# A change to a kernel

A Trainium2 kernel in raw Bass. Each change is traced through the code before it is run; then its result is given, and at the end why.

## The inputs

The reference program's inputs, by name, type and shape:

~~~text
L0_attn_x: float32 [8, 512, 128]
L0_attn_Wq: float32 [128, 128]
L0_attn_bq: float32 [128]
L0_attn_Wk: float32 [128, 128]
L0_attn_bk: float32 [128]
L0_attn_Wv: float32 [128, 128]
L0_attn_bv: float32 [128]
L0_attn_Wo: float32 [128, 128]
L0_attn_bo: float32 [128]
L0_ffn_gate_w: float32 [8, 128]
L0_ffn_gate_b: float32 [8]
L0_ffn_w1: float32 [8, 128, 176]
L0_ffn_b1: float32 [8, 176]
L0_ffn_w3: float32 [8, 128, 176]
L0_ffn_b3: float32 [8, 176]
L0_ffn_w2: float32 [8, 176, 128]
L0_ffn_b2: float32 [8, 128]
L0_ffn_sw1: float32 [128, 176]
L0_ffn_sb1: float32 [176]
L0_ffn_sw3: float32 [128, 176]
L0_ffn_sb3: float32 [176]
L0_ffn_sw2: float32 [176, 128]
L0_ffn_sb2: float32 [128]
L0_c: float32 [8, 128]
L0_wmod: float32 [128, 768]
~~~

## The kernel

This version passes the check below. Parts that the changes do not touch are left out, as marked.

~~~python
from contextlib import ExitStack
import concourse.bass as bass
from concourse import mybir
F32 = mybir.dt.float32
BF16 = mybir.dt.bfloat16
U32 = mybir.dt.uint32
ALU = mybir.AluOpType
ACT = mybir.ActivationFunctionType
AX_X = mybir.AxisListType.X
P = 128
B, N, D = 8, 512, 128
NH, DH, TOP = 16, 8, 32
NQ = N // P
E, HID = 8, 176
FT = -(-(E + 1) * HID // P)
SCALE = DH ** -0.5
EPS = 1e-5
MASKED = -1e30
TAKEN = -1e38
TILES = ((3, 0), (2, 512), (0, 896), (1, 1024))
# ... lines 21 to 29 stand in the diff
        return
    eng.wait_ge(sem, value)
def apart(eng, sem, value):
# ... lines 33 to 39 stand in the diff
            return ctx.enter_context(nc.sbuf_tensor(name, shape, dt))
        def ps(name, shape):
            return ctx.enter_context(nc.psum_tensor(name, shape, F32))
        def sem(name):
            return ctx.enter_context(nc.semaphore(name))
        W = {}
# ... lines 46 to 51 left out
        c_half = sb("c_half", [P, B])
        c_silu = sb("c_silu", [P, B])
# ... lines 54 to 60 stand in the diff
        xin = sb("xin", [P, NQ, D])
        xres = sb("xres", [P, NQ, D])
# ... lines 63 to 66 left out
        mrs = sb("mrs", [P, 2, NQ])
        nmr = sb("nmr", [P, 2, NQ])
# ... lines 69 to 76 stand in the diff
        TOPV = sb("TOPV", [P, 2, NQ, TOP])
        NMAX = sb("NMAX", [P, 2, NQ])
        E1 = sb("E1", [P, 2, COLS])
        E2 = sb("E2", [P, 2, COLS])
        PT = sb("PT", [P, COLS])
# ... lines 82 to 88 left out
        rdif = sb("rdif", [P, NQ, E])
# ... lines 90 to 93 left out
        rbias = sb("rbias", [P, NQ, E])
        rtop = sb("rtop", [P, NQ, 8])
        ridx = sb("ridx", [P, NQ, 8], U32)
# ... lines 97 to 103 stand in the diff
        ft = sb("ft", [P, 2, N])
        ft1 = sb("ft1", [P, 2, N])
        fr = sb("fr", [P, 2, N])
# ... lines 107 to 109 left out
        osum = sb("osum", [P, NQ, D])
        pS = ps("pS", [P, NC_ * 512])
        pT = ps("pT", [P, 512])
        F0 = ps("F0", [P, 512])
        F1 = ps("F1", [P, 512])
        pY = ps("pY", [P, 512])
        pO = ps("pO", [P, 512])
        WO = NH * (DH + 1)
        o_at = {3: pO[:, 0:WO], 2: pO[:, WO:2 * WO], 1: pO[:, 2 * WO:3 * WO], 0: pS[:, COLS:COLS + WO]}
# ... lines 119 to 131 stand in the diff
            return d[bass.ds(b, 1), :, :].rearrange("o (q p) d -> p (o q) d", p=P)
        @block.sync
        def _(sp):
            def load_x(b):
                after(sp, s["ln1_done"], b)
                sp.dma_start(xin[:, :, :], xrows(x_d, b)).then_inc(s["xin_loaded"], 16)
            def load_xres(b):
                after(sp, s["res_done"], b)
                sp.dma_start(xres[:, :, :], xrows(x_d, b)).then_inc(s["xres_loaded"], 16)
# ... lines 141 to 160 stand in the diff
        n_attn_loads = 16 * (len(weights) - len(ffn_names))
        n_ffn_loads = 16 * len(ffn_names)
        @block.gpsimd
        def _(pool):
            pool.memset(minus_half[:, :], -0.5).then_inc(s["const_ready"], 1)
            pool.memset(VX[:, :, :, :], 1.0).then_inc(s["vx_ones"], 1)
# ... lines 167 to 172 stand in the diff
            def rsqrt(ln, bb, bn, step, done):
                apart(pool, s[bn], bb + 1)
                pool.tensor_scalar(veps[:, ln, :], meanvar[:, ln, :, 1], EPS, 1.0, ALU.add, ALU.mult).then_inc(s[step], 1)
                pool.wait_ge(s[step], 3 * bb + 1)
                pool.tensor_tensor(rstd[:, ln, :], veps[:, ln, :], minus_half[:, :], ALU.pow).then_inc(s[step], 1)
                pool.wait_ge(s[step], 3 * bb + 2)
                pool.tensor_tensor(mrs[:, ln, :], meanvar[:, ln, :, 0], rstd[:, ln, :], ALU.mult).then_inc(s[step], 1)
                apart(pool, s[step], 3 * bb + 3)
                pool.tensor_scalar(nmr[:, ln, :], mrs[:, ln, :], -1.0, 1.0, ALU.mult, ALU.mult).then_inc(s[done], 1)
            def neg_max(H, par):
# ... lines 183 to 188 stand in the diff
                    pool.wait_ge(s["e2_done"], 4 * H + k + 1)
                    pool.tensor_tensor(E1[:, par, at:at + n], E1[:, par, at:at + n], E2[:, par, at:at + n],
                                       ALU.subtract).then_inc(s["p_done"], 1)
            def gate_product(T, tp):
                pool.wait_ge(s["c_done"], T + 1)
                pool.tensor_tensor(fu[:, tp, :], fa[:, tp, :], fc[:, tp, :], ALU.mult).then_inc(s["u_done"], 1)
                apart(pool, s["t_done"], T + 1)
                pool.tensor_scalar(ft1[:, tp, :], ft[:, tp, :], 1.0, 1.0, ALU.add, ALU.mult).then_inc(s["t1_done"], 1)
            def weigh(T, tp):
                pool.wait_ge(s["r_done"], T + 1)
                pool.tensor_tensor(fv[:, tp, :], fu[:, tp, :], fr[:, tp, :], ALU.mult).then_inc(s["v_done"], 1)
                pool.wait_ge(s["v_done"], T + 1)
                pool.tensor_tensor(fh[:, tp, :], fv[:, tp, :], ft1[:, tp, :], ALU.mult).then_inc(s["h_done"], 1)
            def head(b, h, ffn, par):
                H = NH * b + h
                neg_max(H, par)
                if ffn:
                    T = FT * (b - 1) + h - FIRST_FFN_HEAD
                    tp = (par + FIRST_FFN_HEAD) % 2
                    gate_product(T, tp)
                    weigh(T, tp)
                keep_selected(H, par)
            def batch(b, prep, ffn):
                head(b, 0, False, 0)
                head(b, 1, False, 1)
                if ffn:
                    rsqrt(1, b - 1, "bn2", "pool_step2", "rstd2")
                if prep:
# ... lines 217 to 237 stand in the diff
                    T = FT * (B - 1) + 1 + 2 * i + j
                    gate_product(T, 1 - j)
                    weigh(T, 1 - j)
        @block.vector
        def _(dve):
            def head(b, h, par):
                H = NH * b + h
                for r in range(TOP // 8):
                    for k, (q, at) in enumerate(TILES):
                        n = P * (q + 1)
                        src = (WORK if r else S)[:, par, at:at + n]
                        if r == 0:
                            if k == 0:
                                apart(dve, s["nmax_done"], H - 1)
                            apart(dve, s["scopied"], NC_ * H + CHUNK_OF[k] + 1)
                        else:
                            apart(dve, s["search"], SEARCH * H + 8 * r - 4 + k + 1)
                        dve.max(TOPV[:, par, q, 8 * r:8 * r + 8], src).then_inc(s["search"], 1)
                    for k, (q, at) in enumerate(TILES):
                        n = P * (q + 1)
                        src = (WORK if r else S)[:, par, at:at + n]
                        if r == 0:
                            apart(dve, s["e2_done"], 4 * (H - 2) + k + 1)
                        apart(dve, s["search"], SEARCH * H + 8 * r + k + 1)
                        dve.match_replace(out=WORK[:, par, at:at + n], in_to_replace=TOPV[:, par, q, 8 * r:8 * r + 8],
                                          in_values=src, imm_value=TAKEN).then_inc(s["search"], 1)
            def statistics(ln, src, bb, step, done):
                for q in range(NQ):
                    dve.bn_stats(stats[:, ln, q, :], src[:, q, :]).then_inc(s[step], 1)
# ... lines 267 to 306 left out
            def routing(b):
                at = [ROUTE * b + 1]
                def step(ins):
                    ins.then_inc(s["route"], 1)
                    at[0] = at[0] + 1
                def settle():
                    apart(dve, s["route"], at[0])
                dve.wait_ge(s["rexp_done"], b + 1)
                dve.wait_ge(s["ffn_loaded"], n_ffn_loads)
# ... lines 316 to 329 left out
                for q in range(NQ):
                    ins = dve.max_index(ridx[:, q, :], rtop[:, q, :], rbias[:, q, :])
# ... lines 332 to 338 left out
                settle()
                step(dve.tensor_tensor(rhit[:, 0, :, :], rhit[:, 0, :, :], rhit[:, 1, :, :], ALU.add))
                settle()
# ... lines 342 to 350 stand in the diff
                    finish(b - 2)
                if ffn:
                    normalise_heads(b - 1, NC_ * (NH * b + 1) + NC_)
                head(b, 1, 1)
                if ffn:
                    residual(b - 1)
                if prep:
                    dve.wait_ge(s["xin_loaded"], 16 * (b + 2))
                    statistics(0, xin, b + 1, "pool_step1_in", "bn1")
                head(b, 2, 0)
                if ffn:
                    logits_minus_max(b - 1)
                head(b, 3, 1)
                if ffn:
                    routing(b - 1)
                with dve.Fori(2, NH // 2) as p:
                    head(b, 2 * p, 0)
                    head(b, 2 * p + 1, 1)
            at = [0]
            def link(ins):
                at[0] += 1
                ins.then_inc(s["setup_dve"], 1)
                dve.wait_ge(s["setup_dve"], at[0])
            dve.wait_ge(s["xin_loaded"], 16)
            statistics(0, xin, 0, "pool_step1_in", "bn1")
            dve.wait_ge(s["setup_act"], 1)
# ... lines 377 to 385 stand in the diff
            for i in (1, 4):
                link(dve.tensor_scalar(mod[:, i, :], mod[:, i, :], 1.0, None, ALU.add))
            for i, m in enumerate((2, 5)):
# ... lines 389 to 407 left out
        def _(act):
            def copy_scores(H, par):
                for i, (lo, hi) in enumerate(CHUNKS):
                    act.wait_ge(s["scores"], NC_ * H + i + 1)
                    if i == 0:
                        after(act, s["search"], SEARCH * (H - 2) + 8)
                        after(act, s["e1_done"], 4 * (H - 1))
                    act.activation(S[:, par, lo:hi], pS[:, lo:hi], ACT.Copy).then_inc(s["scopied"], 1)
            def exp_all(H, par):
                act.wait_ge(s["nmax_done"], H + 1)
                after(act, s["pt_full"], NC_ * (H - 1))
                for k, (q, at) in enumerate(TILES):
                    n = P * (q + 1)
                    act.activation(E1[:, par, at:at + n], S[:, par, at:at + n], ACT.Exp,
                                   bias=NMAX[:, par, q:q + 1], scale=SCALE).then_inc(s["e1_done"], 1)
            def exp_rest(H, par):
                for k, (q, at) in enumerate(TILES):
                    n = P * (q + 1)
# ... lines 426 to 446 stand in the diff
            def layer_norm(ln, src, dst, bb, rstd_sem, done):
                act.wait_ge(s[rstd_sem], bb + 1)
                for q in range(NQ):
                    ins = act.activation(dst[:, q, :], src[:, q, :], ACT.Identity, bias=nmr[:, ln, q:q + 1],
                                         scale=rstd[:, ln, q:q + 1])
                ins.then_inc(s[done], 1)
            def modulate_1(bb):
                act.wait_ge(s["ln1T_full"], bb + 1)
                after(act, s["v_full"], bb)
# ... lines 456 to 469 stand in the diff
                act.activation(VX[:, :, :, 0:DH], F0[:, :].rearrange("p (q h d) -> p q h d", q=NQ, d=DH),
                               ACT.Copy).then_inc(s["v_evac"], 1)
            def attention_out(b):
                act.wait_ge(s["OT_full"], b + 1)
                act.activation(OT[:, :], F0[:, :], ACT.Copy).then_inc(s["OT_evac"], 1)
                act.wait_ge(s["wo_full"], b + 1)
                act.activation(yT[:, :], F1[:, :], ACT.Identity, bias=ga_bo[:, bass.ds(b, 1)],
                               scale=mod[:, 2, bass.ds(b, 1)]).then_inc(s["yT_done"], 1)
            def norm_2(b):
                layer_norm(1, x2, xn2, b, "rstd2", "ln2_done")
                act.wait_ge(s["ln2T_full"], b + 1)
                act.activation(h2T[:, :], F0[:, :], ACT.Identity, bias=mod[:, 3, bass.ds(b, 1)],
                               scale=mod[:, 4, bass.ds(b, 1)]).then_inc(s["h2T_done"], 1)
            def router_exp(b):
                act.wait_ge(s["rsub_done"], b + 1)
# ... lines 485 to 512 stand in the diff
                if ffn:
                    attention_out(b - 1)
                evacuate_probs(H)
# ... lines 516 to 525 left out
                exp_all(H + 3, 1)
                if ffn:
# ... lines 528 to 533 stand in the diff
                exp_rest(H + 3, 1)
                if ffn:
                    route_rows(b - 1)
                    expert_weights(FT * (b - 1), 0)
                with act.Fori(2, NH // 2 - 1) as p:
# ... lines 539 to 555 stand in the diff
            act.wait_ge(s["setup_dve"], SETUP_DVE)
            modulate_1(0)
            evacuate_kq(0)
# ... lines 559 to 569 stand in the diff
            linear_maps(FT * (B - 1), 0, 0)
            route_rows(B - 1)
# ... lines 572 to 578 left out
        def _(pe):
            def four_transposes(dst, src):
                for q in range(NQ):
                    ins = pe.transpose(dst[:, P * q:P * q + P], src[:, q, :] if len(src.shape) == 3
                                       else src[:, P * q:P * q + P], ident[:, :])
# ... lines 584 to 596 stand in the diff
            def values(b, h, next_copied):
                H = NH * b + h
                par = h % 2
                def transposes(i):
                    lo, hi = CHUNKS[i]
                    pe.wait_ge(s["p_done"], 4 * H + (1, 3, 4)[i])
                    after(pe, s["pt_evac"], NC_ * H + i)
                    for c in range(lo, hi, P):
                        ins = pe.transpose(pT[:, c - lo:c - lo + P], E1[:, par, c:c + P], ident[:, :])
                    ins.then_inc(s["pt_full"], 1)
                def product(k):
                    q, at = TILES[k]
                    pe.wait_ge(s["pt_evac"], NC_ * H + CHUNK_OF[k] + 1)
                    pe.wait_ge(s["v_evac"], b + 1)
                    for kb in range(q + 1):
                        ins = pe.matmul(o_at[q][:, h * (DH + 1):(h + 1) * (DH + 1)], PT[:, at + P * kb:at + P * kb + P],
# ... lines 613 to 636 stand in the diff
                pe.wait_ge(s["yT_done"], b + 1)
                four_transposes(F0, yT).then_inc(s["att_full"], 1)
            def norm_2_and_logits(b):
                pe.wait_ge(s["ln2_done"], b + 1)
                four_transposes(F0, xn2).then_inc(s["ln2T_full"], 1)
                pe.wait_ge(s["h2T_done"], b + 1)
                for q in range(NQ):
                    ins = pe.matmul(F1[:, E * q:E * q + E], h2T[:, P * q:P * q + P], W["gwT"][:, :], start=True, stop=True)
                ins.then_inc(s["log_full"], 1)
# ... lines 646 to 706 stand in the diff
                        scores(b, h + 1)
                    elif prep:
                        scores(b + 1, 0)
                    if ffn:
                        if h == 1:
# ... lines 712 to 737 stand in the diff
                .then_inc(s["setup_pe"], 1)
# ... lines 739 to 761 stand in the diff
    import concourse.bacc as bacc
    from concourse.bass_utils import run_bass_kernel_spmd as run
# ... lines 764 to 772 left out
    w2 = np.concatenate([a["L0_ffn_w2"], a["L0_ffn_sw2"][None]], 0).reshape((E + 1) * HID, D)
    w2 = np.pad(w2, ((0, FT * P - w2.shape[0]), (0, 0))).reshape(FT, P, D).transpose(1, 0, 2).reshape(P, FT * D)
# ... lines 775 to 793 stand in the diff
    x_d = nc.dram_tensor("in_x", [B, N, D], F32, kind="ExternalInput").ap()
    w_d = {}
    for name, v in w.items():
# ... lines 797 to 802 stand in the diff
~~~

## The check

Each version is built for the chip and then run in the instruction-level simulator with its race detector on. The run must end, and the outputs must be finite and agree with the reference within bounds. A version can fail by a data race, a semaphore race, a deadlock, NaN or inf, wrong values, a read of memory that it has not written, or a refusal by the build. The simulator fills memory that was never written with NaN and refuses most reads of bytes that still belong to an earlier tile.

## Change 1, to the kernel above

~~~diff
--- before.py
+++ after.py
@@ -21,9 +21,11 @@
 COLS = sum(P * (q + 1) for q, _ in TILES)
 CHUNK_OF = (0, 1, 1, 2)
 CHUNKS = ((0, 512), (512, 1024), (1024, 1280))
+PAIRS = 8
 NC_ = len(CHUNKS)
 SEARCH = 2 * 4 * len(TILES)
-ROUTE = 13
+ROUTE = 12
+WHOLE = 32
 FIRST_FFN_HEAD = NH - FT
 def after(eng, sem, value):
     if isinstance(value, int) and value <= 0:
@@ -33,7 +35,7 @@
     after(eng, sem, value)
     if not isinstance(value, int):
         eng.nop(nofuse=True)
-def build_program(nc, x_d, weights, out_d):
+def build_program(nc, x_d, weights, parts_d, out_d):
     ctx = ExitStack()
     with ctx:
         def sb(name, shape, dt=F32):
@@ -54,7 +56,6 @@
         mod = sb("mod", [P, 6, B])
         g_sign = sb("g_sign", [P, 2, B])
         g_neg = sb("g_neg", [P, 2, B])
-        bq_m = sb("bq_m", [P, 4])
         bo_all = sb("bo_all", [P, 1])
         ga_bo = sb("ga_bo", [P, B])
         minus_half = sb("minus_half", [P, NQ])
@@ -69,8 +70,10 @@
         xn1 = sb("xn1", [P, NQ, D])
         xn2 = sb("xn2", [P, NQ, D])
         hT = sb("hT", [P, N])
-        KT = sb("KT", [P, N])
-        QT = sb("QT", [P, 4, N])
+        KQ = sb("KQ", [P, 2, N])
+        PART = sb("PART", [P, 2, 3, N], BF16)
+        KS = sb("KS", [P, NH // 2, N], BF16)
+        QS = sb("QS", [P, NH // 2, N], BF16)
         VX = sb("VX", [P, NQ, NH, DH + 1])
         S = sb("S", [P, 2, COLS])
         WORK = sb("WORK", [P, 2, COLS])
@@ -97,7 +100,11 @@
         ridf = sb("ridf", [P, NQ, 2])
         rhit = sb("rhit", [P, 2, NQ, E])
         rw = sb("rw", [P, NQ, P])
-        rwT = sb("rwT", [E + 1, N])
+        rhb = sb("rhb", [P, 2, NQ, E], BF16)
+        rrem = sb("rrem", [P, NQ, E])
+        rwT = sb("rwT", [WHOLE + E + 1, N])
+        rwTb = sb("rwTb", [3 * (E + 1), N], BF16)
+        selb = sb("selb", [3 * (E + 1), FT * P], BF16)
         fa = sb("fa", [P, 2, N])
         fc = sb("fc", [P, 2, N])
         fu = sb("fu", [P, 2, N])
@@ -119,13 +126,14 @@
         names = """w_loaded ffn_loaded xin_loaded xres_loaded stored
             const_ready vx_ones rw_ready setup_act setup_dve setup_pe
             scores scopied nmax_done e1_done e2_done search p_done pt_full pt_evac pv_done
-            kq_full k_evac q_evac v_full v_evac
+            k_full q_full k_evac q_evac k_split q_split split_step parts_stored rsplit sel_ready v_full v_evac
             bn1 rstd1 ln1_done ln1T_full hT_done
             norm_done OT_full OT_evac wo_full yT_done att_full res_done bn2 rstd2 ln2_done ln2T_full h2T_done
             log_full rsub_done rexp_done route rw_done rwT_full rwT_done
             up1_full up3_full gate_full a_done c_done u_done t_done t1_done r_done v_done h_done w2_done
             y_full z_done zT_full fin_done norm_step sub_step pool_step1_in pool_step1 pool_step2"""
         s = {n: sem("s_" + n) for n in names.split()}
+        stacked = [sem(f"s_stacked{hp}") for hp in range(NH // 2)]
         ffn_names = ("w1", "w3", "w2", "sel", "b1", "b3", "b2", "gwT", "gb", "iota")
         block = ctx.enter_context(nc.Block())
         def xrows(d, b):
@@ -141,20 +149,52 @@
             def store(b):
                 sp.wait_ge(s["fin_done"], b + 1)
                 sp.dma_start(xrows(out_d, b), osum[:, :, :]).then_inc(s["stored"], 16)
+            def store_parts(bb):
+                for hp in range(NH // 2):
+                    after(sp, stacked[hp], 64 * bb)
+                for side, split in enumerate(("k_split", "q_split")):
+                    sp.wait_ge(s[split], bb + 1)
+                    for a in range(3):
+                        n = min(3, PAIRS - 3 * a)
+                        src = PART[:, side, 0:n, :] if side == 0 else \
+                            PART[:, side, a:a + 1, :].to_broadcast([P, n, N])
+                        sp.dma_start(parts_d[side, 3 * a:3 * a + n, :, :].rearrange("t p n -> p t n"), src)\
+                            .then_inc(s["parts_stored"], 16)
+                apart(sp, s["parts_stored"], 96 * (bb + 1))
+            def load_stacks(bb):
+                for hp in range(NH // 2):
+                    after(sp, s["scores"], NC_ * (NH * (bb - 1) + 2 * hp + 2))
+                    for side, dst in enumerate((KS, QS)):
+                        for e in range(2):
+                            rows = DH * (2 * hp + e)
+                            sp.dma_start(dst[64 * e:64 * e + 64, hp, :], parts_d[side, :, rows:rows + DH, :])\
+                                .then_inc(stacked[hp], 16)
+            def batch(b, old, next_x, prep):
+                if old:
+                    store(b - 2)
+                load_xres(b)
+                if next_x:
+                    load_x(b + 2)
+                if prep:
+                    store_parts(b + 1)
+                    load_stacks(b + 1)
             load_x(0)
             for name in weights:
                 if name not in ffn_names:
                     sp.dma_start(W[name][:, :], weights[name]).then_inc(s["w_loaded"], 16)
-            for name in ffn_names:
+            load_x(1)
+            for name in ffn_names[:1]:
                 sp.dma_start(W[name][:, :], weights[name]).then_inc(s["ffn_loaded"], 16)
-            load_xres(0)
-            load_x(1)
-            with sp.Fori(1, B - 1) as b:
-                load_x(b + 1)
-                load_xres(b)
-                sp.wait_ge(s["fin_done"], b)
-                sp.dma_start(xrows(out_d, b - 1), osum[:, :, :]).then_inc(s["stored"], 16)
-            load_xres(B - 1)
+            store_parts(0)
+            load_stacks(0)
+            for name in ffn_names[1:]:
+                sp.dma_start(W[name][:, :], weights[name]).then_inc(s["ffn_loaded"], 16)
+            batch(0, False, True, True)
+            batch(1, False, True, True)
+            with sp.Fori(2, B - 2) as b:
+                batch(b, True, True, True)
+            batch(B - 2, True, False, True)
+            batch(B - 1, True, False, False)
             store(B - 2)
             store(B - 1)
             sp.wait_ge(s["stored"], 16 * B)
@@ -167,6 +207,7 @@
             pool.memset(rw[:, :, :], 0.0).then_inc(s["rw_ready"], 1)
             pool.wait_ge(s["rw_ready"], 1)
             pool.memset(rw[:, :, E:E + 1], 1.0).then_inc(s["rw_ready"], 1)
+            pool.memset(rw[:, :, WHOLE + E:WHOLE + E + 1], 1.0).then_inc(s["rw_ready"], 1)
             pool.wait_ge(s["w_loaded"], n_attn_loads)
             pool.tensor_copy(identb[:, :], ident[:, :]).then_inc(s["const_ready"], 1)
             pool.tensor_copy(cmaskb[:, :], W["cmask"][:, :]).then_inc(s["const_ready"], 1)
@@ -183,6 +224,31 @@
                 apart(pool, s["search"], SEARCH * H + len(TILES))
                 pool.tensor_scalar(NMAX[:, par, :], TOPV[:, par, :, 0], -SCALE, 1.0, ALU.mult,
                                    ALU.mult).then_inc(s["nmax_done"], 1)
+            def split(bb, side):
+                evac, done = (("k_evac", "k_split"), ("q_evac", "q_split"))[side]
+                at = 4 * bb + 2 * side
+                pool.wait_ge(s[evac], bb + 1)
+                pool.tensor_tensor(KQ[:, side, :], KQ[:, side, :], PART[:, side, 0, :], ALU.subtract)\
+                    .then_inc(s["split_step"], 1)
+                apart(pool, s["split_step"], at + 1)
+                pool.tensor_copy(PART[:, side, 1, :], KQ[:, side, :]).then_inc(s["split_step"], 1)
+                pool.wait_ge(s["split_step"], at + 2)
+                pool.tensor_tensor(PART[:, side, 2, :], KQ[:, side, :], PART[:, side, 1, :], ALU.subtract)\
+                    .then_inc(s[done], 1)
+            def split_weights(b):
+                whole = rw[:, :, WHOLE:WHOLE + E]
+                apart(pool, s["rw_done"], b + 1)
+                steps = (lambda: pool.tensor_copy(rhb[:, 0, :, :], whole),
+                         lambda: pool.tensor_copy(rw[:, :, 0:E], rhb[:, 0, :, :]),
+                         lambda: pool.tensor_tensor(rrem[:, :, :], whole, rhb[:, 0, :, :], ALU.subtract),
+                         lambda: pool.tensor_copy(rhb[:, 1, :, :], rrem[:, :, :]),
+                         lambda: pool.tensor_copy(rw[:, :, E + 1:2 * E + 1], rhb[:, 1, :, :]),
+                         lambda: pool.tensor_tensor(rw[:, :, 2 * E + 2:3 * E + 2], rrem[:, :, :], rhb[:, 1, :, :],
+                                                    ALU.subtract))
+                for i, step in enumerate(steps):
+                    if i:
+                        apart(pool, s["rsplit"], len(steps) * b + i)
+                    step().then_inc(s["rsplit"], 1)
             def keep_selected(H, par):
                 for k, (q, at) in enumerate(TILES):
                     n = P * (q + 1)
@@ -217,21 +283,30 @@
                     rsqrt(0, b + 1, "bn1", "pool_step1", "rstd1")
                 head(b, 2, False, 0)
                 neg_max(NH * b + 3, 1)
+                if prep:
+                    split(b + 1, 0)
+                    split(b + 1, 1)
                 if ffn:
                     gate_product(FT * (b - 1), 0)
                 keep_selected(NH * b + 3, 1)
                 if ffn:
+                    split_weights(b - 1)
                     weigh(FT * (b - 1), 0)
                 with pool.Fori(2, NH // 2) as p:
                     head(b, 2 * p, ffn, 0)
                     head(b, 2 * p + 1, ffn, 1)
             rsqrt(0, 0, "bn1", "pool_step1", "rstd1")
+            split(0, 0)
+            split(0, 1)
+            pool.wait_ge(s["ffn_loaded"], n_ffn_loads)
+            pool.tensor_copy(selb[:, :], W["sel"][:, :]).then_inc(s["sel_ready"], 1)
             batch(0, True, False)
             with pool.Fori(1, B - 1) as b:
                 batch(b, True, True)
             batch(B - 1, False, True)
             rsqrt(1, B - 1, "bn2", "pool_step2", "rstd2")
             gate_product(FT * (B - 1), 0)
+            split_weights(B - 1)
             weigh(FT * (B - 1), 0)
             with pool.Fori(0, (FT - 1) // 2) as i:
                 for j in range(2):
@@ -342,9 +417,9 @@
                 step(dve.tensor_tensor(rdif[:, :, :], rhit[:, 0, :, :], rscore[:, :, :], ALU.mult))
                 settle()
                 after(dve, s["rwT_full"], b)
-                step(dve.tensor_copy(rw[:, :, 0:E], rdif[:, :, :]))
-                settle()
-                dve.tensor_copy(rw[:, :, 0:E], rdif[:, :, :]).then_inc(s["rw_done"], 1)
+                if not isinstance(b, int) or b == 0:
+                    dve.wait_ge(s["rw_ready"], 3)
+                dve.tensor_copy(rw[:, :, WHOLE:WHOLE + E], rdif[:, :, :]).then_inc(s["rw_done"], 1)
             def batch(b, prep, ffn, old):
                 head(b, 0, 0)
                 if old:
@@ -377,9 +452,6 @@
             link(dve.tensor_scalar(c_half[:, :], W["cT"][:, :], 0.5, None, ALU.mult))
             link(dve.scalar_tensor_tensor(out=c_silu[:, :], in0=c_tanh[:, :], scalar=1.0, in1=c_half[:, :],
                                           op0=ALU.add, op1=ALU.mult))
-            for j in range(4):
-                ins = dve.tensor_tensor(bq_m[:, j:j + 1], W["bq"][:, :], W["hmask"][:, j:j + 1], ALU.mult)
-            link(ins)
             dve.wait_ge(s["setup_pe"], 1)
             link(dve.tensor_copy(mod[:, :, :], F0[:, 0:6 * B].rearrange("p (m b) -> p m b", m=6)))
             link(dve.tensor_tensor(bo_all[:, :], W["bo"][:, :], F0[:, 6 * B:6 * B + 1], ALU.add))
@@ -426,21 +498,30 @@
                     act.wait_ge(s["search"], SEARCH * H + SEARCH - 4 + k + 1)
                     act.activation(E2[:, par, at:at + n], WORK[:, par, at:at + n], ACT.Exp,
                                    bias=NMAX[:, par, q:q + 1], scale=SCALE).then_inc(s["e2_done"], 1)
+            def evacuate_chunk(H, i):
+                lo, hi = CHUNKS[i]
+                act.wait_ge(s["pt_full"], NC_ * H + i + 1)
+                if i == 0:
+                    after(act, s["pv_done"], H)
+                act.activation(PT[:, lo:hi], pT[:, 0:hi - lo], ACT.Copy).then_inc(s["pt_evac"], 1)
             def evacuate_probs(H):
-                for i, (lo, hi) in enumerate(CHUNKS):
-                    act.wait_ge(s["pt_full"], NC_ * H + i + 1)
-                    if i == 0:
-                        after(act, s["pv_done"], H)
-                    act.activation(PT[:, lo:hi], pT[:, 0:hi - lo], ACT.Copy).then_inc(s["pt_evac"], 1)
-            def linear_maps(T, t, tp):
+                for i in range(NC_):
+                    evacuate_chunk(H, i)
+            def linear_1(T, t, tp):
                 act.wait_ge(s["up1_full"], T + 1)
                 act.activation(fa[:, tp, :], F0[:, :], ACT.Identity, bias=W["b1"][:, bass.ds(t, 1)])\
                     .then_inc(s["a_done"], 1)
+            def linear_3(T, t, tp):
                 act.wait_ge(s["up3_full"], T + 1)
                 act.activation(fc[:, tp, :], F1[:, :], ACT.Identity, bias=W["b3"][:, bass.ds(t, 1)])\
                     .then_inc(s["c_done"], 1)
+            def half_tanh(T, tp):
                 act.wait_ge(s["u_done"], T + 1)
                 act.activation(ft[:, tp, :], fu[:, tp, :], ACT.Tanh, scale=0.5).then_inc(s["t_done"], 1)
+            def linear_maps(T, t, tp):
+                linear_1(T, t, tp)
+                linear_3(T, t, tp)
+                half_tanh(T, tp)
             def expert_weights(T, tp):
                 act.wait_ge(s["gate_full"], T + 1)
                 act.activation(fr[:, tp, :], F0[:, :], ACT.Copy).then_inc(s["r_done"], 1)
@@ -456,14 +537,13 @@
                 act.activation(hT[:, :], F1[:, :], ACT.Identity, bias=mod[:, 0, bass.ds(bb, 1)],
                                scale=mod[:, 1, bass.ds(bb, 1)]).then_inc(s["hT_done"], 1)
             def evacuate_kq(bb):
-                act.wait_ge(s["kq_full"], 2 * bb + 1)
-                after(act, s["scores"], NC_ * NH * bb)
-                act.activation(KT[:, :], F0[:, :], ACT.Identity, bias=W["bk"][:, 0:1]).then_inc(s["k_evac"], 1)
-                act.wait_ge(s["kq_full"], 2 * bb + 2)
-                for j in range(4):
-                    ins = act.activation(QT[:, j, :], F1[:, :], ACT.Identity, bias=bq_m[:, j:j + 1],
-                                         scale=W["hmask"][:, j:j + 1])
-                ins.then_inc(s["q_evac"], 1)
+                for side, (full, bank, bias, done) in enumerate(
+                        (("k_full", F0, "bk", "k_evac"), ("q_full", F1, "bq", "q_evac"))):
+                    act.wait_ge(s[full], bb + 1)
+                    after(act, s["parts_stored"], 96 * bb)
+                    act.activation(KQ[:, side, :], bank[:, :], ACT.Identity, bias=W[bias][:, 0:1])
+                    act.activation(PART[:, side, 0, :], bank[:, :], ACT.Identity, bias=W[bias][:, 0:1])\
+                        .then_inc(s[done], 1)
             def evacuate_v(bb):
                 act.wait_ge(s["v_full"], bb + 1)
                 after(act, s["pv_done"], NH * bb)
@@ -485,28 +565,40 @@
                 act.activation(rexp[:, :, :], rdif[:, :, :], ACT.Exp).then_inc(s["rexp_done"], 1)
             def route_rows(b):
                 act.wait_ge(s["rwT_full"], b + 1)
-                act.activation(rwT[:, :], F0[0:E + 1, :], ACT.Copy).then_inc(s["rwT_done"], 1)
+                act.activation(rwTb[:, :], F0[0:3 * (E + 1), :], ACT.Copy)
+                act.activation(rwT[WHOLE:WHOLE + E + 1, :], F0[WHOLE:WHOLE + E + 1, :], ACT.Copy)\
+                    .then_inc(s["rwT_done"], 1)
             def gate_experts(b):
                 act.wait_ge(s["y_full"], b + 1)
                 act.activation(zT[:, :], pY[:, :], ACT.Copy, scale=mod[:, 5, bass.ds(b, 1)]).then_inc(s["z_done"], 1)
-            def head(b, h, ffn, par):
+            def head(b, h, ffn, par, more=True):
                 H = NH * b + h
-                copy_scores(H + 1, 1 - par)
-                exp_all(H, par)
+                if more:
+                    copy_scores(H + 1, 1 - par)
                 if ffn:
                     T = FT * (b - 1) + h - FIRST_FFN_HEAD
                     tp = (par + FIRST_FFN_HEAD) % 2
-                    linear_maps(T, h - FIRST_FFN_HEAD, tp)
+                    linear_1(T, h - FIRST_FFN_HEAD, tp)
+                    evacuate_chunk(H - 1, 0)
+                    linear_3(T, h - FIRST_FFN_HEAD, tp)
+                    exp_all(H, par)
+                    evacuate_chunk(H - 1, 1)
+                    half_tanh(T, tp)
+                    evacuate_chunk(H - 1, 2)
                     expert_weights(T, tp)
-                evacuate_probs(H - 1)
+                else:
+                    exp_all(H, par)
+                    evacuate_probs(H - 1)
                 exp_rest(H, par)
-            def batch(b, prep, ffn):
+            def batch(b, prep, ffn, old):
                 H = NH * b
                 copy_scores(H + 1, 1)
                 exp_all(H, 0)
                 if ffn:
                     evacuate_probs(H - 1)
                 evacuate_v(b)
+                if old:
+                    gate_experts(b - 2)
                 exp_rest(H, 0)
                 copy_scores(H + 2, 0)
                 exp_all(H + 1, 1)
@@ -528,6 +620,7 @@
                     router_exp(b - 1)
                 if prep:
                     modulate_1(b + 1)
+                    evacuate_kq(b + 1)
                 if ffn:
                     linear_maps(FT * (b - 1), 0, 0)
                 evacuate_probs(H + 2)
@@ -539,17 +632,7 @@
                     head(b, 2 * p, ffn, 0)
                     head(b, 2 * p + 1, ffn, 1)
                 head(b, NH - 2, ffn, 0)
-                if prep:
-                    evacuate_kq(b + 1)
-                    copy_scores(H + NH, 0)
-                exp_all(H + NH - 1, 1)
-                if ffn:
-                    linear_maps(FT * (b - 1) + FT - 1, FT - 1, 0)
-                    expert_weights(FT * (b - 1) + FT - 1, 0)
-                evacuate_probs(H + NH - 2)
-                exp_rest(H + NH - 1, 1)
-                if ffn:
-                    gate_experts(b - 1)
+                head(b, NH - 1, ffn, 1, more=prep)
             act.wait_ge(s["w_loaded"], n_attn_loads)
             act.activation(c_tanh[:, :], W["cT"][:, :], ACT.Tanh, scale=0.5).then_inc(s["setup_act"], 1)
             layer_norm(0, xin, xn1, 0, "rstd1", "ln1_done")
@@ -559,11 +642,13 @@
             copy_scores(0, 0)
             act.wait_ge(s["vx_ones"], 1)
             act.wait_ge(s["ffn_loaded"], n_ffn_loads)
-            batch(0, True, False)
-            with act.Fori(1, B - 1) as b:
-                batch(b, True, True)
-            batch(B - 1, False, True)
+            batch(0, True, False, False)
+            batch(1, True, True, False)
+            with act.Fori(2, B - 1) as b:
+                batch(b, True, True, True)
+            batch(B - 1, False, True, True)
             evacuate_probs(NH * B - 1)
+            gate_experts(B - 2)
             attention_out(B - 1)
             norm_2(B - 1)
             router_exp(B - 1)
@@ -584,13 +669,14 @@
                 return ins
             def scores(b, h):
                 H = NH * b + h
-                g, j = h // 4, h % 4
-                rows = slice(32 * g, 32 * g + 32)
+                rows = slice(64 * (h % 2), 64 * (h % 2) + 64)
+                if h % 2 == 0:
+                    pe.wait_ge(stacked[h // 2], 64 * (b + 1))
                 for k, (q, at) in enumerate(TILES):
                     n = P * (q + 1)
                     if k != 2:
                         after(pe, s["scopied"], NC_ * (H - 1) + CHUNK_OF[k] + 1)
-                    pe.matmul(pS[:, at:at + n], QT[rows, j, P * q:P * q + P], KT[rows, 0:n], start=True, stop=False)
+                    pe.matmul(pS[:, at:at + n], QS[rows, h // 2, P * q:P * q + P], KS[rows, h // 2, 0:n], start=True, stop=False)
                     ins = pe.matmul(pS[:, at + n - P:at + n], identb[:, :], cmaskb[:, :], start=False, stop=True)
                     if k != 1:
                         ins.then_inc(s["scores"], 1)
@@ -613,24 +699,29 @@
                                         VX[:, kb, h, :], start=kb == 0, stop=kb == q)
                     return ins
                 transposes(0)
+                yield
                 transposes(1)
                 product(0)
+                yield
                 transposes(2)
                 product(1)
+                yield
                 pe.wait_ge(s["scopied"], next_copied)
                 product(2)
                 product(3).then_inc(s["pv_done"], 1)
+                yield
             def project_kq(bb):
                 pe.wait_ge(s["hT_done"], bb + 1)
-                pe.matmul(F0[:, :], W["wkT"][:, :], hT[:, :], start=True, stop=True).then_inc(s["kq_full"], 1)
-                pe.matmul(F1[:, :], W["wqT"][:, :], hT[:, :], start=True, stop=True).then_inc(s["kq_full"], 1)
+                pe.matmul(F0[:, :], W["wkT"][:, :], hT[:, :], start=True, stop=True).then_inc(s["k_full"], 1)
+                pe.matmul(F1[:, :], W["wqT"][:, :], hT[:, :], start=True, stop=True).then_inc(s["q_full"], 1)
             def project_v(bb):
                 for q in range(NQ):
                     ins = pe.matmul(F0[:, P * q:P * q + P], hT[:, P * q:P * q + P], W["wvT"][:, :], start=True, stop=True)
                 ins.then_inc(s["v_full"], 1)
             def attention_out(b):
                 pe.wait_ge(s["norm_done"], b + 1)
-                pe.wait_ge(s["v_evac"], min(b + 2, B) if isinstance(b, int) else b + 2)
+                if not (isinstance(b, int) and b == B - 1):
+                    pe.wait_ge(s["v_evac"], b + 2)
                 four_transposes(F0, osb[:, :, :, :].rearrange("p q h d -> p q (h d)")).then_inc(s["OT_full"], 1)
                 pe.wait_ge(s["OT_evac"], b + 1)
                 pe.matmul(F1[:, :], W["woT"][:, :], OT[:, :], start=True, stop=True).then_inc(s["wo_full"], 1)
@@ -646,61 +737,62 @@
             def norm_1(bb):
                 pe.wait_ge(s["ln1_done"], bb + 1)
                 four_transposes(F1, xn1).then_inc(s["ln1T_full"], 1)
-            def up(T, t):
+            def up1(T, t):
                 pe.matmul(F0[:, :], W["w1"][:, P * t:P * t + P], h2T[:, :], start=True, stop=True)\
                     .then_inc(s["up1_full"], 1)
-                if t and t != FT - 1:
-                    pe.wait_ge(s["c_done"], T)
+            def up3(T, t):
                 pe.matmul(F1[:, :], W["w3"][:, P * t:P * t + P], h2T[:, :], start=True, stop=True)\
                     .then_inc(s["up3_full"], 1)
             def gate(T, t):
-                pe.matmul(F0[:, :], W["sel"][:, P * t:P * t + P], rwT[:, :], start=True, stop=True)\
+                pe.matmul(F0[:, :], selb[:, P * t:P * t + P], rwTb[:, :], start=True, stop=True)\
                     .then_inc(s["gate_full"], 1)
             def down(T, t):
                 pe.wait_ge(s["h_done"], T + 1)
                 pe.matmul(pY[:, :], W["w2"][:, P * t:P * t + P], fh[:, t % 2, :], start=t == 0, stop=False)\
                     .then_inc(s["w2_done"], 1)
-            def expert_tile(b, t, last_copied):
+            def first_tile(b, prep):
+                pe.wait_ge(s["h2T_done"], b + 1)
+                if prep:
+                    pe.wait_ge(s["k_evac"], b + 3)
+                    pe.wait_ge(s["q_evac"], b + 3)
+                else:
+                    pe.wait_ge(s["rsub_done"], b + 1)
+                up1(FT * b, 0)
+                up3(FT * b, 0)
+            def expert_tile(b, t):
                 T = FT * b + t
-                if t == 0:
-                    pe.wait_ge(s["h2T_done"], b + 1)
-                    pe.wait_ge(s["rsub_done"], b + 1)
-                else:
-                    pe.wait_ge(s["r_done"], T)
-                if last_copied is not None:
-                    pe.wait_ge(*last_copied)
-                elif t == FT - 1:
-                    pe.wait_ge(s["c_done"], T)
-                up(T, t)
-                if t:
-                    down(T - 1, t - 1)
-                    weights_of(T, t)
+                pe.wait_ge(s["r_done"], T)
+                up1(T, t)
+                yield
+                pe.wait_ge(s["c_done"], T)
+                up3(T, t)
+                yield
+                down(T - 1, t - 1)
+                yield
+                weights_of(T, t)
+                yield
             def weights_of(T, t):
                 pe.wait_ge(s["a_done"], T + 1)
                 gate(T, t)
             def first_weights(b):
-                pe.wait_ge(s["rw_done"], b + 1)
+                pe.wait_ge(s["rsplit"], 6 * (b + 1))
                 pe.wait_ge(s["a_done"], FT * b + 1)
                 four_transposes(F0, rw).then_inc(s["rwT_full"], 1)
                 pe.wait_ge(s["rwT_done"], b + 1)
                 gate(FT * b, 0)
             def experts_out(b):
                 down(FT * b + FT - 1, FT - 1)
-                pe.matmul(pY[:, :], W["b2"][:, :], rwT[:, :], start=False, stop=True).then_inc(s["y_full"], 1)
+                pe.matmul(pY[:, :], W["b2"][WHOLE:WHOLE + E + 1, :], rwT[WHOLE:WHOLE + E + 1, :], start=False, stop=True).then_inc(s["y_full"], 1)
                 pe.wait_ge(s["z_done"], b + 1)
                 pe.wait_ge(s["c_done"], FT * (b + 1))
                 four_transposes(F1, zT).then_inc(s["zT_full"], 1)
-            def batch(b, prep, ffn):
+            def run(*pieces):
+                for _ in zip(*pieces, strict=True):
+                    pass
+            def batch(b, prep, ffn, old):
                 for h in range(NH):
                     H = NH * b + h
                     last = h == NH - 1
-                    if last and prep:
-                        if ffn:
-                            pe.wait_ge(s["r_done"], FT * (b - 1) + FT - 1)
-                            pe.wait_ge(s["c_done"], FT * (b - 1) + FT - 1)
-                        project_kq(b + 1)
-                        pe.wait_ge(s["k_evac"], b + 2)
-                        pe.wait_ge(s["q_evac"], b + 2)
                     if ffn and h == 1:
                         pe.wait_ge(s["norm_done"], b)
                     if not last:
@@ -712,26 +804,32 @@
                             attention_out(b - 1)
                         elif h == 2:
                             norm_2_and_logits(b - 1)
-                    if h == FIRST_FFN_HEAD and prep:
+                    if h == FIRST_FFN_HEAD:
+                        if prep:
+                            if ffn:
+                                pe.wait_ge(s["rsub_done"], b)
+                            norm_1(b + 1)
+                            project_kq(b + 1)
                         if ffn:
-                            pe.wait_ge(s["rsub_done"], b)
-                        norm_1(b + 1)
-                        pe.wait_ge(s["hT_done"], b + 2)
-                    if ffn and h >= FIRST_FFN_HEAD:
-                        expert_tile(b - 1, h - FIRST_FFN_HEAD, (s["q_evac"], b + 2) if last and prep else None)
+                            first_tile(b - 1, prep)
                     copied = NC_ * (H + 2) if prep or not last else NC_ * (H + 1)
-                    if h:
-                        values(b, h - 1, copied)
+                    if h > FIRST_FFN_HEAD and ffn:
+                        run(expert_tile(b - 1, h - FIRST_FFN_HEAD), values(b, h - 1, copied))
+                    elif h:
+                        run(values(b, h - 1, copied))
                     elif ffn:
-                        values(b - 1, NH - 1, copied)
+                        run(values(b - 1, NH - 1, copied))
                     if h == 0:
+                        pe.wait_ge(s["k_evac"], b + 1)
+                        if old:
+                            pe.wait_ge(s["r_done"], FT * (b - 1))
                         project_v(b)
+                        if old:
+                            experts_out(b - 2)
                     if ffn and h == FIRST_FFN_HEAD:
                         first_weights(b - 1)
-                if ffn:
-                    experts_out(b - 1)
             pe.wait_ge(s["w_loaded"], n_attn_loads)
-            pe.wait_ge(s["setup_dve"], 3)
+            pe.wait_ge(s["setup_dve"], 2)
             for m in range(6):
                 pe.matmul(F0[:, B * m:B * m + B], W["wmod"][:, D * m:D * m + D], c_silu[:, :], start=True, stop=True)
             pe.matmul(F0[:, 6 * B:6 * B + 1], W["woT"][:, :], W["bv"][:, :], start=True, stop=True)\
@@ -739,23 +837,25 @@
             norm_1(0)
             pe.wait_ge(s["setup_dve"], SETUP_DVE)
             project_kq(0)
-            pe.wait_ge(s["q_evac"], 1)
             pe.wait_ge(s["const_ready"], 3)
             scores(0, 0)
-            batch(0, True, False)
+            batch(0, True, False, False)
             pe.wait_ge(s["ffn_loaded"], n_ffn_loads)
-            with pe.Fori(1, B - 1) as b:
-                batch(b, True, True)
-            batch(B - 1, False, True)
-            values(B - 1, NH - 1, NC_ * NH * B)
+            pe.wait_ge(s["sel_ready"], 1)
+            batch(1, True, True, False)
+            with pe.Fori(2, B - 1) as b:
+                batch(b, True, True, True)
+            batch(B - 1, False, True, True)
+            run(values(B - 1, NH - 1, NC_ * NH * B))
+            experts_out(B - 2)
             attention_out(B - 1)
             norm_2_and_logits(B - 1)
-            for t in range(FT):
-                expert_tile(B - 1, t, None)
-                if t == 0:
-                    first_weights(B - 1)
+            first_tile(B - 1, False)
+            first_weights(B - 1)
+            for t in range(1, FT):
+                run(expert_tile(B - 1, t))
             experts_out(B - 1)
-SETUP_DVE = 18
+SETUP_DVE = 17
 _INS = ["L0_attn_x", "L0_c", "L0_wmod"]
 def kernel(**inputs):
     import numpy as np
@@ -775,19 +875,17 @@
     sel = np.zeros((E + 1, FT * P), np.float32)
     for e in range(E + 1):
         sel[e, e * HID:(e + 1) * HID] = 0.5
-    hmask = np.zeros((P, 4), np.float32)
-    for r in range(P):
-        hmask[r, r // DH % 4] = 1
+    b2 = np.concatenate([a["L0_ffn_b2"], a["L0_ffn_sb2"][None]], 0)
     w = {
         "cT": a["L0_c"].T, "wmod": a["L0_wmod"], "ident": np.eye(P, dtype=np.float32),
-        "cmask": np.triu(np.full((P, P), MASKED, np.float32), 1), "hmask": hmask,
+        "cmask": np.triu(np.full((P, P), MASKED, np.float32), 1),
         "wqT": a["L0_attn_Wq"].T, "wkT": a["L0_attn_Wk"].T, "wvT": a["L0_attn_Wv"].T, "woT": a["L0_attn_Wo"].T,
         "bq": col(a["L0_attn_bq"]), "bk": col(a["L0_attn_bk"]), "bv": col(a["L0_attn_bv"]), "bo": col(a["L0_attn_bo"]),
         "gwT": a["L0_ffn_gate_w"].T, "gb": np.tile(a["L0_ffn_gate_b"][None], (P, 1)),
         "iota": np.tile(np.arange(E, dtype=np.float32)[None], (P, 1)),
         "w1": hidden(a["L0_ffn_w1"], a["L0_ffn_sw1"]), "w3": hidden(a["L0_ffn_w3"], a["L0_ffn_sw3"]), "w2": w2,
         "b1": hidden_col(a["L0_ffn_b1"], a["L0_ffn_sb1"]), "b3": hidden_col(a["L0_ffn_b3"], a["L0_ffn_sb3"]),
-        "b2": np.concatenate([a["L0_ffn_b2"], a["L0_ffn_sb2"][None]], 0), "sel": sel,
+        "b2": np.pad(b2, ((WHOLE, 0), (0, 0))), "sel": np.tile(sel, (3, 1)),
     }
     nc = bacc.Bacc("TRN2", target_bir_lowering=False, num_devices=1)
     arrays = {"in_x": np.ascontiguousarray(a["L0_attn_x"])}
@@ -797,6 +895,7 @@
         arrays["in_" + name] = np.ascontiguousarray(v)
         w_d[name] = nc.dram_tensor("in_" + name, list(v.shape), F32, kind="ExternalInput").ap()
     out_d = nc.dram_tensor("out", [B, N, D], F32, kind="ExternalOutput").ap()
-    build_program(nc, x_d, w_d, out_d)
+    parts_d = nc.dram_tensor("parts", [2, PAIRS, P, N], BF16, kind="Internal").ap()
+    build_program(nc, x_d, w_d, parts_d, out_d)
     r = run(nc, [arrays], core_ids=[0])
     return r.results[0]["out"]
~~~

### Trace

1. Hunks in order.
 - Constants: `ROUTE` 13→12, `WHOLE` 32, `PAIRS` 8.
 - Buffers: KT, QT and bq_m go; KQ, PART, bf16 KS and QS, rhb, rrem, rwTb and selb arrive; rwT has 41 rows.
 - Semaphores: kq_full splits in two; k/q split, split_step, parts_stored, rsplit, sel_ready and eight `stacked` are added.
 - SP: parts go to DRAM and return as stacks; the loop becomes batch().
 - Pool: third rw memset, `split`, `split_weights`, selb.
 - DVE: one routing step and the bq_m link go.
 - ACT: `linear_maps` split, probability evacuations interleaved, evacuate_kq earlier, gate_experts one batch later.
 - PE: bf16 scores over 64 rows, generators, `first_tile`, experts_out moved.
 - Host: hmask removed, b2 padded, sel tiled, `parts` added.

2. Stack algebra. K stores for a=0,1,2 give n=3,3,2, so K parts run 0,1,2,0,1,2,0,1. Q broadcasts part a: 0,0,0,1,1,1,2,2. Eight of nine products appear, missing only low×low. 8 pairs × DH 8 = 64 rows per head; `dst[64 * e:64 * e + 64, hp, :]` and the reader's `64 * (h % 2)` agree. The values stay finite and close to fp32.

3. Load DMA shape: the destination is [64, 512], the source `parts_d[side, :, rows:rows + DH, :]` is [8, 8, 512]. Element counts and order match, and the SBUF side takes partitions from dim 0 alone, with unit row step. Whether the builder accepts unlike shapes is not shown; this stays a residual risk.

4. Is DRAM `parts` protected? One store_parts makes 6 DMAs = 96, and `apart(sp, s["parts_stored"], 96 * (bb + 1))` precedes the loads. Each stack gets 4 DMAs = 64. The next store waits for all eight at 64*bb. For bb=1 that is 64, exactly batch 0's loads. Every wait is for the full sum, as the Trainium skill's DMA page requires.

5. KS/QS reuse: for bb=1, hp=0 the wait is scores ≥ 3*2=6, heads 0 and 1; for hp=7 it is 48, through head 15. PE issues head 15's scores at h=14 and scores(1,0) at h=15, needing only stacked[0] ≥ 128. No circle forms.

6. KQ and PART reuse: ACT waits parts_stored ≥ 96*bb. Those stores waited on both splits, hence on pool's KQ reads. In `split`, bb=0 gives waits 1,2 for side 0 and 3,4 for side 1; bb=1 gives 5,6,7,8. Two split_step increments per side agree. The KQ activation has no increment, but the following PART activation on the same FIFO engine carries it.

7. Startup: SP store_parts(0) needs k_split, from pool after rsqrt(0,0) and k_evac. ACT's evacuate_kq(0) precedes copy_scores(0,0). Pool waits for all ffn loads only after both splits, and SP issues the other nine after load_stacks(0). PE waits stacked[0] ≥ 64. The sequence advances.

8. Middle SP batch b=3: store(1) needs fin_done 2; load_xres(3) needs res_done 3 from DVE batch 3; load_x(5) needs ln1_done 5. PE experts_out(1) at h=0 feeds finish(1). The last trips, batches 6 and 7, store 4 and 5, then 6 and 7.

9. Head 3: could split block ACT? Pool does neg_max(3) first, so exp_all(H+3) can run; ACT then reaches modulate_1 and evacuate_kq. PE at h=3 does norm_1 and project_kq before first_tile. `first_tile(b - 1)` waits k_evac and q_evac at b+2, which ACT supplies before linear_maps. Pool gate_product follows split, and half_tanh follows linear_3. Closed.

10. FFN head H, tile T. FT = ceil(1584/128) = 13, FIRST_FFN_HEAD = 3. PE: up1, transposes 0; up3, transposes 1, product 0; down, transposes 2, product 1; gate, products 2 and 3. ACT: linear_1, chunk 0, linear_3, exp_all, chunk 1, tanh, chunk 2, expert_weights. Transposes 1 need chunk 0, already evacuated; down(T-1) needs pool weigh(T-1), which from h = 5 on precedes keep_selected(H-1). Tanh needs gate_product(T), after neg_max(H). Both generators yield four times, so `strict=True` holds.

11. F0/F1. project_v(b) waits k_evac b+1 and, if old, r_done FT*(b-1), the final gate read. For b=2 that is 13. experts_out writes F1 after c_done FT*(b-1). Its DVE reader finish precedes normalise_heads, and PE waits norm_done at h=1 before attention_out. In the tail, experts_out(B-2) waits h_done 91, which implies r_done 91, so F0 is free. The DVE tail is left out.

12. pY: experts_out(b-2) waits z_done at h=0; tile 0's down with start=True comes at h=4. fh[0] serves both t=12 and next t=0, but pool needs r_done for the new tile, whose gate follows the old down on PE.

13. Does DVE blocking in finish(b-2) close a cycle? ACT gate_experts comes after exp_all(H,0), evacuate_probs(H-1) and evacuate_v. Exp_all needs head(b,0)'s first search, before finish on DVE. Values(b-1,15) need pool keep_selected(H-1), fed by the previous batch's exp_rest. Nothing there needs DVE's head 1.

14. rw layout: high 0:8, one at 8; mid 9:17; low 18:26; columns 17 and 26 zero; whole 32:40, one at 40. `np.tile(sel, (3, 1))` has 27 rows and rwTb 27, so the shared row counts once. 0.5 is exact in bf16. b2 padded to 41 rows is read at 32:41 against rwT 32:41; both start at partition 32. All read rows are written by memset or copies.

15. Split of weights: rw_done b+1, five chained rsplit waits, PE waits 6*(b+1). DVE waits `rw_ready` 3 the first time, covering every memset, and rwT_full b before overwriting. rwT's rewrite follows y's matmul, because first_weights follows experts_out on PE. ROUTE loses exactly one step; some of routing is left out.

16. setup_dve: the bq_m link was number 3, so c_silu is 2 and the total 17. The removed q_evac wait in PE setup is replaced by stacked[0], whose stores depend on both evacuations. project_v(0) waits k_evac 1. Bank 2's products stay behind scopied.

17. Space: about 30 KiB new against 10 KiB removed; the visible buffers come to roughly 175 KiB of 208.

18. Weighing: no certain fault was found. The riskiest new access is PE reading KS/QS from the DRAM round trip, closed by `pe.wait_ge(stacked[h // 2], 64 * (b + 1))`. The unlike DMA shapes and unseen tail lines leave some doubt. The forecast is that the version should pass.

Verdict before the run: it passes the check (chance of passing: 76 in 100).

### Result

The version passed the check.

## Why change 1 passed

A near version failed with a semaphore race:

~~~text
SemaphoreRace: SP (I-96) increments semaphore 129:s_stacked0 from 64 to 80 and is not ordered after PE (I-6833)'s wait for it >= 64, which can be met by SP (I-96) (incremented it to 16), SP (I-109) (incremented it to 32), SP (I-116) (incremented it to 48), SP (I-123) (incremented it to 64) and also by SP (I-109) (incremented it to 32), SP (I-116) (incremented it to 48), SP (I-123) (incremented it to 64) and this update: on hardware the wait may pass after either.
~~~

From that version to this one (the hunks that bear on the fault; one other is left out):

~~~diff
--- before.py
+++ after.py
@@ -134,4 +134,5 @@
             y_full z_done zT_full fin_done norm_step sub_step pool_step1_in pool_step1 pool_step2"""
         s = {n: sem("s_" + n) for n in names.split()}
+        stacked = [sem(f"s_stacked{hp}") for hp in range(NH // 2)]
         ffn_names = ("w1", "w3", "w2", "sel", "b1", "b3", "b2", "gwT", "gb", "iota")
         block = ctx.enter_context(nc.Block())
@@ -150,6 +151,6 @@
                 sp.dma_start(xrows(out_d, b), osum[:, :, :]).then_inc(s["stored"], 16)
             def store_parts(bb):
-                for par in range(2):
-                    after(sp, s[f"stacked{par}"], 4 * 64 * bb)
+                for hp in range(NH // 2):
+                    after(sp, stacked[hp], 64 * bb)
                 for side, split in enumerate(("k_split", "q_split")):
                     sp.wait_ge(s[split], bb + 1)
@@ -162,16 +163,11 @@
                 apart(sp, s["parts_stored"], 96 * (bb + 1))
             def load_stacks(bb):
-                with sp.Fori(0, NH // 4) as i:
-                    for par in range(2):
-                        hp = 2 * i + par
-                        done = 4 * 64 * bb + 64 * i
-                        if not (isinstance(bb, int) and bb == 0):
-                            sp.wait_ge(s[f"stacked{par}"], done)
-                            sp.wait_ge(s["scores"], NC_ * (NH * (bb - 1) + 2 * hp + 2))
-                        for side, dst in enumerate((KS, QS)):
-                            for e in range(2):
-                                sp.dma_start(dst[64 * e:64 * e + 64, bass.ds(hp, 1), :].rearrange("r o n -> r (o n)"),
-                                             parts_d[side, :, bass.ds(2 * DH * hp + DH * e, DH), :])\
-                                    .then_inc(s[f"stacked{par}"], 16)
+                for hp in range(NH // 2):
+                    after(sp, s["scores"], NC_ * (NH * (bb - 1) + 2 * hp + 2))
+                    for side, dst in enumerate((KS, QS)):
+                        for e in range(2):
+                            rows = DH * (2 * hp + e)
+                            sp.dma_start(dst[64 * e:64 * e + 64, hp, :], parts_d[side, :, rows:rows + DH, :])\
+                                .then_inc(stacked[hp], 16)
             def batch(b, old, next_x, prep):
                 if old:
@@ -676,5 +672,5 @@
                 rows = slice(64 * (h % 2), 64 * (h % 2) + 64)
                 if h % 2 == 0:
-                    pe.wait_ge(s[f"stacked{h // 2 % 2}"], 4 * 64 * b + 64 * (h // 4 + 1))
+                    pe.wait_ge(stacked[h // 2], 64 * (b + 1))
                 for k, (q, at) in enumerate(TILES):
                     n = P * (q + 1)
~~~

It could most easily break at PE's `pe.wait_ge(stacked[h // 2], 64 * (b + 1))`. That wait must be met only by the four DMAs of its own pair.

In the near version one semaphore served four head pairs. `stacked0` took pairs 0, 2, 4 and 6. For batch 0 the test `if not (isinstance(bb, int) and bb == 0)` skipped SP's waits, so pair 2's DMAs were issued while pair 0's were in flight. The message shows this. The wait for 64 can be met by I-96, I-109, I-116 and I-123. It can also be met by the last three plus I-96's second trip, and then one of pair 0's stacks may be missing.

The passing version has `stacked = [sem(f"s_stacked{hp}") for hp in range(NH // 2)]`, so before batch 1 each semaphore gets exactly 4 × 16 = 64. Later increments are held back twice: `after(sp, stacked[hp], 64 * bb)` waits for the previous batch's DMAs. The `scores` wait in `load_stacks` follows PE work issued after PE's own wait.

The rule comes from the message and agrees with the Trainium skill's DMA page: two DMAs in flight on one semaphore can fill each other's count.

On a chip. No chip run of this version is shown, and a pass in the simulator leaves that open.

The trace in hindsight. Steps 4 and 5 decided it: 64 per stack and batch, and `scores` thresholds 6 and 48. They use those waits to protect `parts` and KS/QS. Neither asks whether a later DMA's increment could meet PE's wait, which is the question the near version fails.

The recount agrees on 96 and 64, split waits 1 to 8, `FT` = 13, `h_done` 91, 27 and 41 rows, and `SETUP_DVE` 17.

The pass settles step 3's doubt over unlike DMA shapes for the build and simulator. Steps 11, 13, 15 and 17 lean partly on left-out DVE or allocation lines.

To carry over. When DMAs for several buffers are issued without waits between them, check that each consumer's threshold can be reached only by its own buffer's DMAs, or that it is the full sum of all of them. Also check that the next increment of that semaphore is ordered after the consumer's wait or after the increments which that wait counted, the first batch included.
